# A change to a kernel

A Trainium2 kernel in raw Bass. Each change is traced through the code before it is run; then its result is given, and at the end why.

## The inputs

The reference program's inputs, by name, type and shape:

~~~text
x: float32 [128, 64, 128]
ctx_1024: float32 [128, 64, 128]
L0_xattn_Wk_w: float32 [128, 128]
L0_xattn_Wk_b: float32 [128]
L0_xattn_Wq_w: float32 [128, 128]
L0_xattn_Wq_b: float32 [128]
L0_xattn_Wv_w: float32 [128, 128]
L0_xattn_Wv_b: float32 [128]
L0_xattn_Wo_w: float32 [128, 128]
L0_xattn_Wo_b: float32 [128]
L0_ffn_qweights: int32 [6, 128, 128]
L0_ffn_scales: float32 [6, 128, 8]
L0_ffn_biases: float32 [6, 128]
L0_ffn_lora_a: float32 [6, 32, 128]
L0_ffn_lora_b: float32 [6, 128, 32]
L0_ffn_ln_gamma: float32 [3, 128]
L0_ffn_ln_beta: float32 [3, 128]
~~~

## The kernel

This version passes the check below. Parts that the changes do not touch are left out, as marked.

~~~python
from contextlib import ExitStack
import concourse.bass as bass
from concourse import mybir
F32 = mybir.dt.float32
F16 = mybir.dt.float16
BF16 = mybir.dt.bfloat16
I32 = mybir.dt.int32
ALU = mybir.AluOpType
ACT = mybir.ActivationFunctionType
AX_X = mybir.AxisListType.X
AX_XY = mybir.AxisListType.XY
BATCH, SEQ, D = 128, 64, 128
HEADS = 16
DH = D // HEADS
TOKENS = BATCH * SEQ
P = 128
TILE = P
CHUNK = 512
TPC = CHUNK // TILE
ADJ = 2
BANDS = HEADS // ADJ
NCHUNK = TOKENS // CHUNK
PPC = CHUNK // (2 * SEQ)
GROUPS = 4
SLOTS = HEADS // GROUPS
# ... lines 26 to 33 left out
STACK_DMAS = SLOTS + 2
ROW_BQ, ROW_BK, ROW_BV, ROW_BO = 0, 1, 2, 3
ROW_BL = 4
ROW_GAMMA = ROW_BL + NLIN
ROW_BETA = ROW_GAMMA + NBLK
# ... lines 39 to 45 stand in the diff
    ctx_t = ctx_in.rearrange("b s d -> (b s) d").rearrange("(c t p) d -> c p t d", t=TPC, p=P)
    out_t = out.rearrange("b s d -> (b s) d").rearrange("(c t p) d -> c p t d", t=TPC, p=P)
    x_pt = x.rearrange("b s d -> (b s) d").rearrange("(c t p) d -> p c t d", t=TPC, p=P)
    q_dram = nc.dram_tensor("q_parts", [NCHUNK, P, 2, 2 * CHUNK], F16, kind="Internal").ap()
    k_dram = nc.dram_tensor("k_parts", [NCHUNK, P, 2, CHUNK], F16, kind="Internal").ap()
    with ExitStack() as es:
# ... lines 52 to 57 left out
        ident = sb("ident", [P, P])
# ... lines 59 to 61 left out
        w_in = {k: sb("w_in_" + k, [P, P]) for k in "qkvo"}
# ... lines 63 to 70 left out
        wq_c = sb("wq_c", [P, P])
# ... lines 72 to 96 left out
        x_all = sb("x_all", [P, NCHUNK, TPC, D])
        ctx_sb = [sb(f"ctx_sb{i}", [P, TPC, D]) for i in range(2)]
# ... lines 99 to 113 left out
        att_t = [sb(f"att_t{i}", [P, 2, CHUNK // 2]) for i in range(2)]
# ... lines 115 to 125 left out
        wo_ps = ps("wo_ps", [P, CHUNK])
        work0 = ps("work0", [P, CHUNK])
        work1 = ps("work1", [P, CHUNK])
        bank = [score_ps[0][:, 0:CHUNK], score_ps[0][:, CHUNK:], score_ps[1][:, 0:CHUNK], score_ps[1][:, CHUNK:],
                att_ps[:, :], wo_ps[:, :], work0[:, :], work1[:, :]]
        s_wk_load = sem("s_wk_load")
# ... lines 132 to 138 left out
        s_wq = sem("s_wq")
# ... lines 140 to 144 left out
        s_tr = sem("s_tr")
        s_wready = sem("s_wready")
        s_pick = sem("s_pick")
        s_deq = sem("s_deq")
        s_lbt_ps = sem("s_lbt_ps")
        s_lbt = sem("s_lbt")
# ... lines 151 to 160 left out
        s_ctxin = [sem(f"s_ctxin{i}") for i in range(2)]
# ... lines 162 to 164 left out
        s_xln = sem("s_xln")
        s_xln_ps = sem("s_xln_ps")
# ... lines 167 to 175 left out
        h_xln, h_xln_ps, h_xln_t = sem("h_xln"), sem("h_xln_ps"), sem("h_xln_t")
        h_q_ps, h_q_hi, h_q_rest, h_q_lo = sem("h_q_ps"), sem("h_q_hi"), sem("h_q_rest"), sem("h_q_lo")
        h_stack, h_k_stack = sem("h_stack"), sem("h_k_stack")
# ... lines 179 to 182 left out
        s_wo = sem("s_wo")
# ... lines 184 to 204 left out
        def live(c):
            return not isinstance(c, int) or 0 <= c < NCHUNK
        def some(count):
            return not isinstance(count, int) or count > 0
        def band(head):
# ... lines 210 to 218 stand in the diff
            for c in range(2):
                body(c, c % 2, c // 2)
            with eng.Fori(1, 6) as i:
                body(2 * i, 0, i)
                body(2 * i + 1, 1, i)
            for c in range(12, NCHUNK + 2):
                body(c, c % 2, c // 2)
        def steps(eng, body):
            for t in range(FIRST_STEP, 8):
                body(t, t % 2)
            with eng.Fori(4, 7) as i:
                body(2 * i, 0)
                body(2 * i + 1, 1)
            for t in range(14, NCHUNK + STAGES - 1):
                body(t, t % 2)
        def layer_bank(i):
            return bank[4 + i // 4][:, P * (i % 4):P * (i % 4 + 1)]
        def half_columns(u):
            return slice(2 * TILE * u, 2 * TILE * (u + 1))
        def first_layer_bank(v, t, par):
            if v == 1 and isinstance(t, int) and t < FIRST_STEP:
                return bank[6 if t == 2 else 2]
            return bank[(5 if par else 2) if v == 1 else 3 - v]
# ... lines 242 to 245 left out
        def transpose_bank(v, t, par):
            if isinstance(t, int) and t < FIRST_STEP:
                return bank[3]
            return (None, bank[2 if par else 5], bank[4], bank[3])[v]
        def second_layer_bank(v, t):
            return bank[6] if isinstance(t, int) and t < FIRST_STEP else (None, bank[4], bank[3])[v]
        block = es.enter_context(nc.Block())
        @block.sync
        def _(sp):
            def store_q(k, par):
                sp.wait_ge(s_q_lo, k + 1)
                sp.dma_start(q_dram[k], parts[par][:, 0, :, :].rearrange("f l t -> f (l t)").unsqueeze(1)
                             .broadcast_to([P, 2, 2 * CHUNK])).then_inc(s_q_out, 16)
            def store_k(k, par):
                sp.wait_ge(s_k_lo, k + 1)
                sp.dma_start(k_dram[k], parts[par][:, 1, :, :]).then_inc(s_k_out, 16)
            def gather_q(k, par):
                sp.wait_ge(s_q_out, 16 * k)
                src = q_dram[k].rearrange("(g s j) a (l t) -> s (j a l) g t", g=GROUPS, s=SLOTS, l=2)
                for s in range(SLOTS):
                    r = ROWS_PER_SLOT * s
                    sp.dma_start(q_stack[par][r:r + ROWS_PER_SLOT, :, s % 2, :], src[s]).then_inc(s_stack[par], 16)
            def gather_k(k, par):
                sp.wait_ge(s_k_out, 16 * (k + 1))
                src = k_dram[k].rearrange("(g r) l t -> (r l) g t", g=GROUPS)
                for a in range(2):
                    sp.dma_start(k_stack[par][a:P:2, :, :], src).then_inc(s_stack[par], 16)
            def store_first_q(u, l, done):
                sp.wait_ge(done, 1)
                dst = q_dram[0].rearrange("f a (l t) -> f a l t", l=2)[:, :, l, half_columns(u)]
                src = parts[0][:, 0, l, half_columns(u)].unsqueeze(1).broadcast_to([P, 2, 2 * TILE])
                sp.dma_start(dst, src).then_inc(h_q_out[u], 16)
            def gather_first_q(u, stack):
                sp.wait_ge(h_q_out[u], 16 * 2)
                src = q_dram[0].rearrange("(g s j) a (l t) -> s (j a l) g t", g=GROUPS, s=SLOTS, l=2)
                for s in range(SLOTS):
                    r = ROWS_PER_SLOT * s
                    sp.dma_start(q_stack[0][r:r + ROWS_PER_SLOT, :, s % 2, half_columns(u)],
# ... lines 284 to 291 stand in the diff
                    sp.dma_start(w_in[k][:, :], src).then_inc(s_vo_load, 16)
                sp.dma_start(lb_in[:, :, :], lb.rearrange("l o r -> o l r")).then_inc(s_fload, 16)
                sp.dma_start(la_in[:, :, :], la.rearrange("l r d -> r l d")).then_inc(s_fload, 16)
                sp.dma_start(qw_in[:, :, :], qw.rearrange("l o d -> o l d")).then_inc(s_fload, 16)
                sp.dma_start(qs_in[:, :, :], qs.rearrange("l o s -> o l s")).then_inc(s_fload, 16)
                sp.dma_start(x_all[:, 2:4, :, :], x_pt[:, 2:4, :, :]).then_inc(s_xin[2], 16)
# ... lines 298 to 302 left out
                sp.wait_ge(s_const, 4)
                gather_first_q(0, h_stack)
                gather_first_q(1, s_stack[0])
                sp.wait_ge(s_ctx_ps, 1)
                sp.dma_start(ctx_sb[0][:, :, :], ctx_t[2]).then_inc(s_ctxin[0], 16)
                store_k(1, 1)
                store_q(1, 1)
                sp.wait_ge(s_ctx_ps, 2)
                sp.dma_start(ctx_sb[1][:, :, :], ctx_t[3]).then_inc(s_ctxin[1], 16)
                gather_k(1, 1)
                sp.wait_ge(s_const, 7)
                gather_q(1, 1)
            def chunk(c, par, half):
                if live(c + 2):
                    store_q(c + 2, par)
                if live(c + 4):
                    sp.wait_ge(s_ctx_ps, c + 3)
                    sp.dma_start(ctx_sb[par][:, :, :], ctx_t[c + 4]).then_inc(s_ctxin[par], 16)
                    sp.dma_start(x_all[:, c + 4, :, :], x_t[c + 4]).then_inc(s_xnext[par], 16)
                if live(c + 2):
                    sp.wait_ge(s_scores, PPC * (c + 1))
# ... lines 324 to 326 left out
            def step(t, par):
                k = t - 7
                if live(k):
                    sp.wait_ge(p_out, k + 1)
                    sp.dma_start(out_t[k], x_all[:, k, :, :]).then_inc(s_store, 16)
            prologue()
            chunks(sp, chunk)
            steps(sp, step)
            sp.wait_ge(s_store, 16 * NCHUNK)
        @block.gpsimd
        def _(pool):
            nc.gpsimd.memset(ident[:, :], 0.0).then_inc(s_const, 1)
            pool.wait_ge(s_const, 1)
            nc.gpsimd.affine_select(out=ident[:, :], in_=ident[:, :], compare_op=ALU.not_equal, fill=1.0, base=0,
# ... lines 341 to 346 left out
            def first_scale(k):
                pool.wait_ge(s_veps, k + 1)
                if some(k):
                    pool.wait_ge(s_xln, k)
                input_scale()
            def input_variance(k):
                pool.wait_ge(s_bn, k + 1)
                pool.wait_ge(s_xln, k)
# ... lines 355 to 367 left out
            def prologue():
                first_scale(0)
                pool.wait_ge(s_const, 2)
                nc.gpsimd.tensor_scalar(centre[:, :], ident[:, :], -1.0 / D, None, ALU.add).then_inc(s_const, 1)
# ... lines 372 to 377 left out
            def chunk(c, par, half):
                for p in range(PPC):
                    n = PPC * c + p
                    mc = c - (p == 0)
                    if live(mc):
                        m = n - 1
                        pool.wait_ge(s_rz, m + 1)
                        e = probs[(p - 1) % 4]
                        by_query = rz[(p - 1) % 4][:, :].unsqueeze(1).unsqueeze(3)
                        nc.gpsimd.tensor_tensor(e[:, :, :, :], e[:, :, :, :],
                                                by_query.broadcast_to([P, BANDS, SEQ, ADJ]),
# ... lines 389 to 395 stand in the diff
                                        ALU.pow).then_inc(p_rs[v], 1)
            def step(t, par):
                for v, k in ((3, t - 6), (2, t - 4)):
# ... lines 399 to 421 left out
            steps(pool, step)
        @block.vector
        def _(dve):
# ... lines 425 to 438 left out
            def centred_query_weights():
                dve.wait_ge(s_wq_load, 16)
                nc.vector.tensor_reduce(wq_sum[:, :], w_in["q"][:, :], AX_X, ALU.add).then_inc(s_wq, 1)
                dve.wait_ge(s_wq, 1)
                nc.vector.tensor_scalar(wq_mean[:, :], wq_sum[:, :], -2.0 / D, None, ALU.mult).then_inc(s_wq, 1)
                dve.wait_ge(s_wq, 2)
                nc.vector.tensor_scalar(wq_c[:, :], w_in["q"][:, :], 2.0, wq_mean[:, :], ALU.mult,
                                        ALU.add).then_inc(s_wq, 1)
            def identities():
                dve.wait_ge(s_const, 2)
                nc.vector.tensor_copy(ident_bf[:, :], ident[:, :]).then_inc(s_cast, 1)
                nc.vector.tensor_scalar(neg_ident[:, :], ident[:, :], -1.0, None, ALU.mult).then_inc(s_cast, 1)
            def pick_columns():
                dve.wait_ge(s_const, 2)
                nc.vector.tensor_tensor(pick_a[:, :], ident[:, 0:NROWS], ident[:, 32:32 + NROWS], ALU.add).then_inc(s_pick, 1)
# ... lines 454 to 456 left out
                nc.vector.tensor_tensor(pick[:, :], pick_a[:, :], ident[:, 64:64 + NROWS], ALU.add).then_inc(s_pick, 1)
# ... lines 458 to 460 left out
            def bias_columns():
                dve.wait_ge(s_row_load, 16 * 7)
                nc.vector.tensor_copy(rows_h[:, :].rearrange("p (h j) -> p h j", j=DH),
                                      rows[:, :].rearrange("p (j h) -> p h j", j=DH)).then_inc(s_wperm, 1)
# ... lines 465 to 480 left out
            def output_weights():
                dve.wait_ge(s_zero, 2)
                dve.wait_ge(s_vo_load, 16 * 2)
                wo_cols = w_in["o"][:, :].rearrange("p (j o u) -> p o u j", o=2, u=8)
# ... lines 485 to 494 left out
            def first_key_parts():
                dve.wait_ge(s_wready, 4)
# ... lines 497 to 512 left out
            def low_rank_rows():
                dve.wait_ge(s_lbt_ps, 2)
                nc.vector.tensor_copy(lb_t[:, 0:4, :].rearrange("r l p -> r (l p)"), bank[0][0:RANK, :])
                nc.vector.tensor_copy(lb_t[:, 4:NLIN, :].rearrange("r l p -> r (l p)"),
                                      bank[1][0:RANK, 0:2 * P]).then_inc(s_lbt, 1)
            def effective_weights():
                dve.wait_ge(s_deq, 2)
                dve.wait_ge(s_lora, 2)
                nc.vector.tensor_tensor(w_eff[:, 0:4, :], bank[4].rearrange("p (l d) -> p l d", d=D), w_deq[:, 0:4, :],
                                        ALU.add).then_inc(s_weff, 1)
                nc.vector.tensor_tensor(w_eff[:, 4:NLIN, :], bank[5][:, 0:2 * P].rearrange("p (l d) -> p l d", d=D),
                                        w_deq[:, 4:NLIN, :], ALU.add).then_inc(s_weff, 1)
                dve.wait_ge(s_weff, 1)
                nc.vector.tensor_reduce(fold[:, 0:1], w_eff[:, 0, :], AX_X, ALU.add).then_inc(s_fold, 1)
                dve.wait_ge(s_fold, 1)
                dve.wait_ge(s_wready, 4)
                nc.vector.tensor_tensor(fold[:, 1:2], cols[:, ROW_BL:ROW_BL + 1], fold[:, 0:1],
                                        ALU.subtract).then_inc(s_fold, 1)
                dve.wait_ge(s_fold, 2)
                nc.vector.tensor_scalar(fold[:, 2:3], fold[:, 1:2], 1.0 / D, None, ALU.mult).then_inc(s_fold, 1)
                dve.wait_ge(s_fold, 3)
                nc.vector.tensor_scalar(w_eff[:, 0, :], w_eff[:, 0, :], fold[:, 2:3], None,
                                        ALU.add).then_inc(s_weff, 1)
# ... lines 536 to 574 left out
                dve.wait_ge(p_mv[1], 2 * k + 2)
                nc.vector.scalar_tensor_tensor(ve2[1][:, lo:hi], ag[:, 1, :], 1.0 / D, ag[:, 3, :], ALU.mult,
                                               ALU.add).then_inc(p_st[1], 1)
            def prologue():
# ... lines 579 to 586 stand in the diff
                bias_parts()
# ... lines 588 to 594 stand in the diff
                    if live(c):
                        dve.wait_ge(s_scores, n + 1)
                        if some(n - 1):
                            dve.wait_ge(s_shifted, n - 1)
# ... lines 599 to 601 left out
                    if p == 1 and live(c + 3):
                        if not isinstance(c, int) or c + 3 >= 4:
# ... lines 604 to 613 left out
                        dve.wait_ge(s_zsum, m + 1)
                        nc.vector.reciprocal(rz[(p - 1) % 4][:, :], zsum[q][:, :]).then_inc(s_rz, 1)
                    if p == 3 and live(c - 2):
                        dve.wait_ge(s_wo, c - 1)
# ... lines 618 to 626 stand in the diff
                return ins
            def layer_stats(v, lo, src):
                for i in range(TPC):
                    ins = nc.vector.bn_stats(st2[v][:, lo + i, :], src[:, TILE * i:TILE * (i + 1)])
                return ins
            def step(t, par):
                if isinstance(t, int) and t <= FIRST_STEP:
                    dve.wait_ge(s_x2, t + 1 if t < FIRST_STEP else NCHUNK)
                if live(t) and isinstance(t, int) and t <= FIRST_STEP:
# ... lines 636 to 638 left out
                if live(t - 6):
                    dve.wait_ge(p_y[3], t - 5)
                    layer_stats(3, 0, bank[0]).then_inc(p_bn[3], 1)
                    combine_layer(3, t - 6)
                if live(t - 4):
                    dve.wait_ge(p_y[2], t - 3)
                    layer_stats(2, 0, bank[1]).then_inc(p_bn[2], 1)
# ... lines 646 to 651 left out
                if not isinstance(t, int) or (t >= FIRST_STEP and live(t + 1)):
                    input_stats(t + 1)
                for v, k in ((2, t - 5), (3, t - 7), (1, t - 3)):
                    if v == 3 and live(k):
                        dve.wait_ge(p_c[3], k + 1)
                        nc.vector.tensor_tensor(x_all[:, k, :, :], by_token(bank[6]), x_all[:, k, :, :],
                                                ALU.add).then_inc(p_out, 1)
                    elif live(k):
# ... lines 660 to 667 left out
            steps(dve, step)
        @block.scalar
        def _(act):
            def transposed(k, source, count):
                act.wait_ge(s_tr, count)
                nc.scalar.activation(w_t[k][:, :].rearrange("p (h j) -> p h j", j=DH),
                                     source[:, 0:P].rearrange("p (j h) -> p h j", j=DH), ACT.Copy).then_inc(s_wready, 1)
            def transposed_layers():
                act.wait_ge(s_lint_ps, 1)
                nc.scalar.activation(lin_t[:, 0:4, :].rearrange("p l d -> p (l d)"), bank[4], ACT.Copy).then_inc(s_lint, 4)
                act.wait_ge(s_lint_ps, 2)
                nc.scalar.activation(lin_t[:, 4:NLIN, :].rearrange("p l d -> p (l d)"), bank[5][:, 0:2 * P],
                                     ACT.Copy).then_inc(s_lint, 2)
            def normalised_input(k):
                act.wait_ge(s_rstd, k + 1)
                if some(k):
                    act.wait_ge(s_xln_ps, k)
                for t in range(TPC):
                    ins = nc.scalar.activation(xln[:, t, :], x_all[:, k, t, :], ACT.Copy, scale=half_rstd[:, t:t + 1])
                ins.then_inc(s_xln, 1)
            def context_columns(k, par):
                act.wait_ge(s_ctx_ps, k + 1)
                if some(k - 1):
                    act.wait_ge(s_v_ps, k - 1)
                nc.scalar.activation(ctx_tr[par][:, :], work1[:, :], ACT.Copy).then_inc(s_ctx_t, 1)
            def input_columns(k):
                act.wait_ge(s_xln_ps, k + 1)
                if some(k):
                    act.wait_ge(s_q_ps, k)
                nc.scalar.activation(xln_t[:, :], work0[:, :], ACT.Copy).then_inc(s_xln_t, 1)
            def q_high(k, par):
                act.wait_ge(s_q_ps, k + 1)
                if isinstance(k, int) and k == 2:
                    for u in range(2):
                        act.wait_ge(h_q_out[u], 16 * 2)
                elif some(k - 2):
                    act.wait_ge(s_q_out, 16 * (k - 2))
                nc.scalar.activation(parts[par][:, 0, 0, :], work0[:, :], ACT.Identity,
                                     bias=cols_h[:, ROW_BQ:ROW_BQ + 1]).then_inc(s_q_hi, 1)
            def q_low(k, par):
                act.wait_ge(s_q_rest, k + 1)
                nc.scalar.activation(parts[par][:, 0, 1, :], work0[:, :], ACT.Identity,
                                     bias=cols_h[:, ROW_BQ:ROW_BQ + 1]).then_inc(s_q_lo, 1)
            def k_high(k, par):
                act.wait_ge(s_k_ps, k + 1)
                if some(k - 1):
                    act.wait_ge(s_k_out, 16 * (k - 1))
                nc.scalar.activation(parts[par][:, 1, 0, :], work1[:, :], ACT.Identity,
                                     bias=cols_h[:, ROW_BK:ROW_BK + 1]).then_inc(s_k_hi, 1)
            def k_low(k, par):
                act.wait_ge(s_k_rest, k + 1)
                nc.scalar.activation(parts[par][:, 1, 1, :], work1[:, :], ACT.Identity,
                                     bias=cols_h[:, ROW_BK:ROW_BK + 1]).then_inc(s_k_lo, 1)
            def value_blocks(k, par):
                for b in range(2):
                    dst = v_diag[par][SEQ * b:SEQ * (b + 1), :].rearrange("p (u a e) -> p u a e", a=4, e=16)
                    ins = nc.scalar.activation(
                        dst[:, :, 0:4:3, DH * b:DH * (b + 1)],
# ... lines 726 to 739 stand in the diff
                for t in (2 * u, 2 * u + 1):
                    ins = nc.scalar.activation(xln[:, t, :], x_all[:, 0, t, :], ACT.Copy, scale=half_rstd[:, t:t + 1])
                ins.then_inc(done, 1)
            def first_columns(u, src, ready, done):
                act.wait_ge(ready, 1)
                nc.scalar.activation(xln_t[:, half_columns(u)], src[:, half_columns(u)], ACT.Copy).then_inc(done, 1)
# ... lines 746 to 749 left out
            def gather_first_k():
                act.wait_ge(s_k_out, 16)
                src = k_dram[0].rearrange("(g r) l t -> (r l) g t", g=GROUPS)
                for a in range(2):
                    act.dma_start(k_stack[0][a:P:2, :, :], src).then_inc(h_k_stack, 16)
# ... lines 755 to 787 stand in the diff
                    n = PPC * c + p
                    act.wait_ge(s_shifted, n + 1)
                    if some(n - 3):
                        act.wait_ge(s_pv, n - 3)
# ... lines 792 to 796 left out
                if isinstance(c, int) and c == 0:
                    act.wait_ge(s_v_ps, 1)
                    act.wait_ge(s_vzero, 2)
                    value_blocks(0, 0)
# ... lines 801 to 815 stand in the diff
                        act.wait_ge(s_wo, c - 2)
                    nc.scalar.activation(att_t[1 - par][:, :, :].rearrange("p o t -> p (o t)"), att_ps[:, :],
                                         ACT.Copy).then_inc(s_att_t, 1)
                if live(c):
                    exponentials(2)
# ... lines 821 to 827 stand in the diff
                    normalised_input(c + 3)
                if live(c + 1):
                    act.wait_ge(s_v_ps, c + 2)
# ... lines 831 to 837 stand in the diff
                    act.wait_ge(p_zt[v], k)
                for t in range(TPC):
                    ins = nc.scalar.activation(z[v][0][:, t, :], src[:, TILE * t:TILE * (t + 1)], ACT.Copy,
                                               scale=rs2[v][:, lo + t:lo + t + 1])
                ins.then_inc(p_z[v], 1)
            def step(t, par):
# ... lines 844 to 853 left out
                if live(t - 6):
                    normalise(3, t - 6, 0, t - 5, bank[0])
                gelu(1, t - 3)
                if live(t - 5):
                    if live(t - 6):
                        act.wait_ge(p_z[3], t - 5)
                    nc.scalar.activation(by_token(bank[0]), seed_rows(3), ACT.Copy).then_inc(p_seed3, 1)
                if live(t - 4):
                    normalise(2, t - 4, 0, t - 3, bank[1])
                if live(t - 3):
                    if live(t - 4):
                        act.wait_ge(p_z[2], t - 3)
                    elif isinstance(t, int) and t == 3:
                        act.wait_ge(s_seed, 4)
                        act.wait_ge(s_exp, PPC * NCHUNK)
                    nc.scalar.activation(by_token(bank[1]), seed_rows(2), ACT.Copy).then_inc(p_seed2, 1)
                if live(t - 1):
# ... lines 871 to 874 left out
                    nc.scalar.activation(h[0][(par - 1) % 2][:, :], bank[7], ACT.Identity,
# ... lines 876 to 880 left out
            steps(act, step)
        @block.tensor
        def _(pe):
            def value_and_output_weights():
                pe.wait_ge(s_vo_load, 16 * 2)
                nc.tensor.transpose(bank[2][:, 0:P], w_in["v"][:, :], ident[:, :]).then_inc(s_tr, 1)
                pe.wait_ge(s_wperm, 5)
                for o in range(2):
                    for b in range(2):
                        ins = nc.tensor.transpose(bank[4][:, P * (2 * o + b):P * (2 * o + b + 1)],
                                                  wo_split[:, o, b, :], ident[:, :])
                ins.then_inc(s_tr, 1)
            def low_rank_columns():
                pe.wait_ge(s_fload, 16 * 4)
                for i in range(NLIN):
                    ins = nc.tensor.transpose(bank[i // 4][0:RANK, P * (i % 4):P * (i % 4 + 1)], lb_in[:, i, :],
                                              ident[:, :])
                ins.then_inc(s_lbt_ps, 2)
            def low_rank_products():
                pe.wait_ge(s_lbt, 1)
                pe.wait_ge(s_wready, 6)
                pe.wait_ge(h_q_lo, 1)
                for i in range(NLIN):
                    ins = nc.tensor.matmul(layer_bank(i), lb_t[:, i, :], la_in[:, i, :], start=True, stop=True)
                ins.then_inc(s_lora, 2)
            def transpose_layers():
                pe.wait_ge(s_weff, 3)
                pe.wait_ge(s_const, 5)
                for i in range(0, NLIN, 2):
                    nc.tensor.matmul(layer_bank(i), w_eff[:, i, :], centre[:, :], start=True, stop=True)
                    ins = nc.tensor.transpose(layer_bank(i + 1), w_eff[:, i + 1, :], ident[:, :])
                    if i > 0:
                        ins.then_inc(s_lint_ps, 1)
# ... lines 914 to 917 left out
            def first_layer_rows():
                pe.wait_ge(s_neg_last, 1)
                pe.wait_ge(s_lint, NLIN)
                for v in range(2):
                    ins = nc.tensor.matmul(att_ps[:, P * v:P * (v + 1)], pick_row[:, 3 + v, :], bias3[:, :], start=v == 0,
                                           stop=v == 0, skip_group_check=True)
                nc.tensor.matmul(att_ps[:, P:2 * P], neg_last[:, :], lin_t[:, 4, :], start=False, stop=True,
                                 skip_group_check=True).then_inc(s_seed_ps, 1)
            def project_out(t, att):
                b, u = t % 2, t // 2
                for o in range(2):
                    ins = nc.tensor.matmul(wo_ps[:, TILE * t:TILE * (t + 1)], att[:, o, TILE * u:TILE * (u + 1)],
                                           wo_t[:, o, b, :], start=False, stop=o == 1, skip_group_check=True)
                return ins
            def scores(mp, mb):
                for grp in range(GROUPS):
                    for b in range(2):
                        q0, k0 = query0(mp, b), TILE * mp + SEQ * b
                        for r in range(2):
                            half_rows = slice(64 * r, 64 * (r + 1))
                            c0 = CHUNK * r + 2 * SEQ * grp
                            ins = nc.tensor.matmul(
                                score_ps[mp % 2][SEQ * b:SEQ * (b + 1), c0:c0 + 2 * SEQ],
                                k_stack[mb][half_rows, grp, k0:k0 + SEQ],
                                q_stack[mb][half_rows, grp, :, q0:q0 + SEQ],
                                start=grp == 0, stop=False, skip_group_check=True,
                                tile_position=(64 * r, SEQ * b))
                ins.then_inc(s_scores, 1)
            def transpose_context(par):
                dst = work1[:, :].rearrange("p (u v b k) -> p u b v k", u=2, v=2, b=2)
                for t in range(TPC):
                    ins = nc.tensor.transpose(dst[:, t // 2, t % 2], ctx_sb[par][:, t, :], ident[:, :])
                ins.then_inc(s_ctx_ps, 1)
            def transpose_input():
                for t in range(TPC):
                    ins = nc.tensor.transpose(work0[:, TILE * t:TILE * (t + 1)], xln[:, t, :], ident[:, :])
                ins.then_inc(s_xln_ps, 1)
            def project_q(k):
                pe.wait_ge(s_xln_t, k + 1)
                nc.tensor.matmul(work0[:, :], w_t["q"][:, :], xln_t[:, :], start=True, stop=False,
                                 skip_group_check=True).then_inc(s_q_ps, 1)
            def project_k(k, par):
                pe.wait_ge(s_ctx_t, k + 1)
                nc.tensor.matmul(work1[:, :], w_t["k"][:, :], ctx_tr[par][:, :], start=True, stop=False,
                                 skip_group_check=True).then_inc(s_k_ps, 1)
            def project_v(par):
                bias_rows(work0[:, :], 0, head_major=True)
                for q in range(PPC):
                    ins = nc.tensor.matmul(work0[:, TILE * q:TILE * (q + 1)], ctx_tr[par][:, TILE * q:TILE * (q + 1)],
                                           w_t["v"][:, :], start=False, stop=True, skip_group_check=True)
                ins.then_inc(s_v_ps, 1)
            def q_remainder(k, par):
                pe.wait_ge(s_q_hi, k + 1)
                nc.tensor.matmul(work0[:, :], neg_ident[:, :], parts[par][:, 0, 0, :], start=False, stop=True,
# ... lines 972 to 976 left out
            def keep_awake(count):
                for i in range(count):
                    nc.tensor.matmul(bank[6][:, 0:P], ident[:, :], ident[:, :], start=True, stop=True)
            def first_transposes(u, dst, ready, done):
                pe.wait_ge(ready, 1)
                for t in (2 * u, 2 * u + 1):
                    ins = nc.tensor.transpose(dst[:, TILE * t:TILE * (t + 1)], xln[:, t, :], ident[:, :])
                ins.then_inc(done, 1)
            def first_q(u, dst, ready, done):
                pe.wait_ge(ready, 1)
                nc.tensor.matmul(dst[:, half_columns(u)], w_t["q"][:, :], xln_t[:, half_columns(u)], start=True,
                                 stop=False, skip_group_check=True).then_inc(done, 1)
# ... lines 989 to 991 left out
                                 stop=True, skip_group_check=True).then_inc(done, 1)
            def prologue():
                pe.wait_ge(s_const, 2)
# ... lines 995 to 1040 stand in the diff
                    mc, mp = (c, p + 1) if p < 3 else (c + 1, 0)
                    if live(mc):
                        m = n + 1
                        mb = par if p < 3 else 1 - par
# ... lines 1045 to 1047 left out
                        elif isinstance(m, int) and m == 2:
                            pe.wait_ge(s_stack[0], 16 * SLOTS)
# ... lines 1050 to 1052 left out
                        scores(mp, mb)
                    if live(c):
                        pe.wait_ge(s_negmax, n + 1)
                        for o in range(2):
                            ins = nc.tensor.matmul(score_ps[p % 2][:, CHUNK * o:CHUNK * (o + 1)], ident_bf[:, :],
# ... lines 1058 to 1065 stand in the diff
                        transpose_context(par)
                    if p == 1 and live(c + 2):
                        project_q(c + 2)
                    if p == 2 and live(c + 2):
                        project_k(c + 2, par)
                    if p == 3 and live(c + 1):
                        if live(c + 2):
                            pe.wait_ge(s_q_lo, c + 3)
# ... lines 1074 to 1086 stand in the diff
                    mc, mp = (c, p - 2) if p >= 2 else (c - 1, p + 2)
                    if live(mc):
                        m = n - 2
                        mb = par if p >= 2 else 1 - par
# ... lines 1091 to 1108 left out
                    if p == 0 and live(c + 2):
                        pe.wait_ge(s_xln, c + 3)
                        pe.wait_ge(s_v, c + 1)
                        transpose_input()
                    if p == 1 and live(c + 2):
# ... lines 1114 to 1120 stand in the diff
                    ins = nc.tensor.transpose(dst[:, TILE * t:TILE * (t + 1)], z[v][i][:, t, :], ident[:, :])
                ins.then_inc(p_zt[v], 1)
            def first_layer(v, hk, dst):
                for t in range(TPC):
# ... lines 1125 to 1128 left out
            def step(t, par):
                if isinstance(t, int):
                    if t == 1:
                        pe.wait_ge(s_k_lo, NCHUNK)
                    elif t == 2:
                        pe.wait_ge(s_v, NCHUNK)
                    elif t == 3:
                        pe.wait_ge(s_exp, PPC * NCHUNK)
                    elif t == FIRST_STEP:
                        pe.wait_ge(s_x2, NCHUNK)
                for v, k in ((3, t - 6), (2, t - 4), (1, t - 2)):
# ... lines 1140 to 1143 left out
                    if live(k):
# ... lines 1145 to 1147 left out
                        elif v == 2:
                            pe.wait_ge(p_seed2, k + 1)
                        elif isinstance(t, int) and t <= FIRST_STEP:
                            if some(k):
                                pe.wait_ge(p_z[1], k)
                        elif live(t - 4):
# ... lines 1154 to 1161 left out
                if live(t - 1):
                    if some(t - 1):
                        pe.wait_ge(p_h[0], t - 1)
                    transpose_z(0, t - 1, bank[7], 1 - par)
                if live(t - 7):
# ... lines 1167 to 1170 left out
                    for i in range(TPC):
                        nc.tensor.matmul(bank[6][:, TILE * i:TILE * (i + 1)],
                                         h[2][1 - par][:, TILE * i:TILE * (i + 1)], ident[:, :], is_transpose=True,
                                         start=i == 0, stop=False, skip_group_check=True)
                for v, k in ((2, t - 5), (3, t - 7), (1, t - 3)):
                    if live(k):
                        pe.wait_ge(p_g[v], k + 1)
                        if v == 3:
                            for i in range(TPC):
                                ins = nc.tensor.matmul(bank[6][:, TILE * i:TILE * (i + 1)],
# ... lines 1181 to 1190 left out
            steps(pe, step)
# ... lines 1192 to 1209 left out
~~~

## The check

Each version is built for the chip and then run in the instruction-level simulator with its race detector on. The run must end, and the outputs must be finite and agree with the reference within bounds. A version can fail by a data race, a semaphore race, a deadlock, NaN or inf, wrong values, a read of memory that it has not written, or a refusal by the build. The simulator fills memory that was never written with NaN and refuses most reads of bytes that still belong to an earlier tile. The race detector takes semaphore waits and drains, with what follows from them, as order. Queue order serves between TensorE's matmuls and transposes, except in the row-tile case below; on another engine it does not order a compute instruction's write after an earlier compute instruction's read, whatever the distance. It also counts as data races, when nothing orders them, two engines on one PSUM bank and 32-partition quadrant, reads included; two matmuls from different row tiles of one tiling mode into one bank and quadrant; and two Pool instructions in which different Q7 cores both read or both write the same 16 partitions, the cores being counted from each operand's start partition. A wait on an engine's compute instruction covers its earlier compute instructions. Most reads of SBUF or PSUM bytes last written under another tensor's name are refused, padding included.

## Change 1, to the kernel above

~~~diff
--- before.py
+++ after.py
@@ -39,7 +39,10 @@
 NROWS = ROW_BETA + NBLK
 BIAS_ROWS = [ROW_BV, ROW_BO, ROW_BL, ROW_BL + 2, ROW_BL + 4]
 STAGES = 8
-EARLY = {0: (12, 3), 1: (13, 3), 2: (15, 0), 3: (16, 0), 4: (16, 2)}
+EARLY = {"PE": {0: (12, 3), 1: (13, 3), 2: (15, 0), 4: (16, 2)},
+         "DVE": {0: (12, 3), 1: (13, 3), 2: (15, 1), 3: (16, 0), 4: (16, 3)},
+         "ACT": {0: (12, 3), 1: (13, 3), 2: (15, 2), 3: (15, 3), 4: (16, 2)},
+         "POOL": {0: (12, 3), 1: (13, 3), 2: (15, 1), 3: (16, 0), 4: (16, 2)}}
 FIRST_STEP = 5
 def build(nc, x, ctx_in, wk, bk, wq, bq, wv, bv, wo, bo, qw, qs, qb, la, lb, gamma, beta, out):
     x_t = x.rearrange("b s d -> (b s) d").rearrange("(c t p) d -> c p t d", t=TPC, p=P)
@@ -210,9 +213,9 @@
             return GROUPS * (head // 2 % 2) + head // SLOTS
         def query0(pair, b):
             return 256 * (pair // 2) + SEQ * (pair % 2) + TILE * b
-        def early_steps(c, p, step):
+        def early_steps(eng, c, p, step):
             if isinstance(c, int):
-                for t, place in EARLY.items():
+                for t, place in EARLY[eng].items():
                     if place == (c, p):
                         step(t, t % 2)
         def chunks(eng, body):
@@ -284,8 +287,9 @@
                                  src[s][:, :, half_columns(u)]).then_inc(stack, 16)
             def prologue():
                 sp.dma_start(x_all[:, 0, :, :], x_t[0]).then_inc(s_xin[0], 16)
+                sp.dma_start(w_in["k"][:, :], wk).then_inc(s_wk_load, 16)
+                sp.dma_start(ctx_sb[0][:, :, :], ctx_t[0]).then_inc(s_ctxin[0], 16)
                 sp.dma_start(w_in["q"][:, :], wq).then_inc(s_wq_load, 16)
-                sp.dma_start(ctx_sb[0][:, :, :], ctx_t[0]).then_inc(s_ctxin[0], 16)
                 sp.dma_start(x_all[:, 1, :, :], x_t[1]).then_inc(s_xin[1], 16)
                 sp.dma_start(ctx_sb[1][:, :, :], ctx_t[1]).then_inc(s_ctxin[1], 16)
                 for k, src in (("v", wv), ("o", wo)):
@@ -389,7 +393,7 @@
                                                 ALU.mult).then_inc(s_probs, 1)
                     if p == 1 and live(c + 3):
                         input_variance(c + 3)
-                    early_steps(c, p, step)
+                    early_steps("POOL", c, p, step)
             def norm_scales(v, lo, hi, count):
                 pool.wait_ge(p_st[v], count)
                 nc.gpsimd.tensor_tensor(rs2[v][:, lo:hi], ve2[v][:, lo:hi], minus_half[:, lo:hi],
@@ -579,8 +583,8 @@
                 pick_columns()
                 identities()
                 next_input(0)
+                centred_query_weights()
                 bias_columns()
-                centred_query_weights()
                 first_key_parts()
                 next_input(1)
                 output_weights()
@@ -588,7 +592,6 @@
                 low_rank_rows()
                 dequantised_weights()
                 next_input(2)
-                effective_weights()
             def chunk(c, par, half):
                 for p in range(PPC):
                     n = PPC * c + p
@@ -618,9 +621,11 @@
                         nc.vector.tensor_tensor(x_all[:, c - 2, :, :],
                                                 wo_ps[:, :].rearrange("p (t d) -> p t d", t=TPC),
                                                 x_all[:, c - 2, :, :], ALU.add).then_inc(s_x2, 1)
-                    if isinstance(c, int) and c == 0 and p == 1:
+                    if isinstance(c, int) and c == 0 and p == 0:
+                        effective_weights()
+                    if isinstance(c, int) and c == 0 and p == 2:
                         first_layer_seeds()
-                    early_steps(c, p, step)
+                    early_steps("DVE", c, p, step)
             def input_stats(k):
                 for i in range(TPC):
                     ins = nc.vector.bn_stats(st2[1][:, i, :], x_all[:, k, i, :])
@@ -726,14 +731,13 @@
                         work0[SEQ * b:SEQ * (b + 1), :].rearrange("p (u s j) -> p u s j", s=2, j=DH), ACT.Copy)
                 ins.then_inc(s_v, 1)
             def bias_loads():
-                act.dma_start(w_in["k"][:, :], wk).then_inc(s_wk_load, 16)
                 for r, src in ((ROW_BQ, bq), (ROW_BK, bk), (ROW_BV, bv), (ROW_BO, bo)):
                     act.dma_start(rows[r:r + 1, :], src.rearrange("(a n) -> a n", a=1)).then_inc(s_row_load, 16)
                 act.dma_start(rows[ROW_BL:ROW_BL + NLIN, :], qb).then_inc(s_row_load, 16)
                 act.dma_start(rows[ROW_GAMMA:ROW_GAMMA + NBLK, :], gamma).then_inc(s_row_load, 16)
                 act.dma_start(rows[ROW_BETA:ROW_BETA + NBLK, :], beta).then_inc(s_row_load, 16)
             def bias_columns():
-                act.wait_ge(s_tr, 2)
+                act.wait_ge(s_tr, 3)
                 nc.scalar.activation(cols[:, :], bank[3][:, 0:NROWS], ACT.Copy).then_inc(s_wready, 1)
                 nc.scalar.activation(cols_h[:, :], bank[3][:, NROWS:2 * NROWS], ACT.Copy).then_inc(s_wready, 1)
             def first_input(u, done):
@@ -755,33 +759,33 @@
             def prologue():
                 bias_loads()
                 transposed("k", bank[1], 1)
-                context_columns(0, 0)
-                bias_columns()
                 act.wait_ge(s_rstd, 1)
                 first_input(0, h_xln)
-                transposed("q", bank[0], 3)
+                context_columns(0, 0)
+                transposed("q", bank[0], 2)
+                first_columns(0, wo_ps, h_xln_ps, h_xln_t)
+                bias_columns()
+                first_input(1, s_xln)
                 act.wait_ge(s_wready, 4)
-                first_columns(0, wo_ps, h_xln_ps, h_xln_t)
-                first_input(1, s_xln)
                 first_q_part(0, 0, wo_ps, h_q_ps, h_q_hi)
                 first_q_part(0, 1, wo_ps, h_q_rest, h_q_lo)
                 first_columns(1, work0, s_xln_ps, s_xln_t)
                 first_q_part(1, 0, work0, s_q_ps, s_q_hi)
                 first_q_part(1, 1, work0, s_q_rest, s_q_lo)
+                normalised_input(1)
                 gather_first_k()
-                normalised_input(1)
                 context_columns(1, 1)
+                input_columns(1)
+                k_high(1, 1)
+                q_high(1, 1)
+                k_low(1, 1)
+                q_low(1, 1)
                 transposed("v", bank[2], 4)
                 act.wait_ge(s_tr, 5)
                 nc.scalar.activation(wo_t[:, :, :, :].rearrange("p o b n -> p (o b n)"), bank[4],
                                      ACT.Copy).then_inc(s_wready, 1)
-                k_high(1, 1)
-                input_columns(1)
-                k_low(1, 1)
                 nc.scalar.activation(neg_last[:, :], cols[:, ROW_BL + 5:ROW_BL + 6].broadcast_to([P, P]), ACT.Copy,
                                      scale=-1.0).then_inc(s_neg_last, 1)
-                q_high(1, 1)
-                q_low(1, 1)
                 normalised_input(2)
             def chunk(c, par, half):
                 def exponentials(p):
@@ -801,15 +805,15 @@
                 if live(c + 2):
                     context_columns(c + 2, par)
                     input_columns(c + 2)
-                if isinstance(c, int) and c == 0:
-                    transposed_layers()
-                early_steps(c, 0, step)
+                early_steps("ACT", c, 0, step)
                 if live(c):
                     exponentials(1)
                 if live(c + 2):
                     q_high(c + 2, par)
                     q_low(c + 2, par)
-                early_steps(c, 1, step)
+                if isinstance(c, int) and c == 0:
+                    transposed_layers()
+                early_steps("ACT", c, 1, step)
                 if live(c - 1):
                     act.wait_ge(s_pv, PPC * c)
                     if some(c - 2):
@@ -821,7 +825,7 @@
                 if live(c + 2):
                     k_high(c + 2, par)
                     k_low(c + 2, par)
-                early_steps(c, 2, step)
+                early_steps("ACT", c, 2, step)
                 if live(c):
                     exponentials(3)
                 if live(c + 3):
@@ -831,7 +835,7 @@
                     if live(c - 1):
                         act.wait_ge(s_pv, PPC * c)
                     value_blocks(c + 1, 1 - par)
-                early_steps(c, 3, step)
+                early_steps("ACT", c, 3, step)
             def normalise(v, k, lo, count, src):
                 act.wait_ge(p_rs[v], count)
                 if some(k):
@@ -995,46 +999,47 @@
                 keep_awake(6)
                 pe.wait_ge(s_wk_load, 16)
                 nc.tensor.transpose(bank[1][:, 0:P], w_in["k"][:, :], ident[:, :]).then_inc(s_tr, 1)
+                keep_awake(2)
                 pe.wait_ge(s_ctxin[0], 16)
                 transpose_context(0)
+                pe.wait_ge(s_wq, 3)
+                nc.tensor.transpose(bank[0][:, 0:P], wq_c[:, :], ident[:, :]).then_inc(s_tr, 1)
+                first_transposes(0, wo_ps, h_xln, h_xln_ps)
                 pe.wait_ge(s_wperm, 1)
                 nc.tensor.transpose(bank[3][:, 0:NROWS], rows[:, :], ident[0:NROWS, 0:NROWS])
                 nc.tensor.transpose(bank[3][:, NROWS:2 * NROWS], rows_h[:, :],
                                     ident[0:NROWS, 0:NROWS]).then_inc(s_tr, 1)
-                pe.wait_ge(s_wq, 3)
-                nc.tensor.transpose(bank[0][:, 0:P], wq_c[:, :], ident[:, :]).then_inc(s_tr, 1)
                 pe.wait_ge(s_wready, 1)
                 project_k(0, 0)
-                first_transposes(0, wo_ps, h_xln, h_xln_ps)
+                pe.wait_ge(s_wready, 2)
+                first_q(0, wo_ps, h_xln_t, h_q_ps)
+                first_transposes(1, work0, s_xln, s_xln_ps)
                 pe.wait_ge(s_cast, 2)
                 k_remainder(0, 0)
-                pe.wait_ge(s_wready, 4)
-                first_q(0, wo_ps, h_xln_t, h_q_ps)
-                first_transposes(1, work0, s_xln, s_xln_ps)
                 first_q_remainder(0, wo_ps, h_q_hi, h_q_rest)
                 first_q(1, work0, s_xln_t, s_q_ps)
                 pe.wait_ge(s_ctxin[1], 16)
                 pe.wait_ge(s_k_lo, 1)
                 transpose_context(1)
                 first_q_remainder(1, work0, s_q_hi, s_q_rest)
+                value_and_output_weights()
                 low_rank_columns()
-                value_and_output_weights()
-                project_k(1, 1)
                 pe.wait_ge(s_xln, 2)
                 pe.wait_ge(s_q_lo, 1)
                 transpose_input()
+                project_k(1, 1)
+                project_q(1)
                 k_remainder(1, 1)
-                project_q(1)
-                low_rank_products()
                 q_remainder(1, 1)
+                pe.wait_ge(h_k_stack, 16 * 2)
+                pe.wait_ge(h_stack, 16 * SLOTS)
+                pe.wait_ge(s_lbt, 1)
+                scores(0, 0)
                 pe.wait_ge(s_pick, 2 + len(BIAS_ROWS))
                 pe.wait_ge(s_split, 7)
                 pe.wait_ge(s_q_lo, 2)
+                pe.wait_ge(s_wready, 5)
                 project_v(0)
-                pe.wait_ge(h_k_stack, 16 * 2)
-                pe.wait_ge(h_stack, 16 * SLOTS)
-                scores(0, 0)
-                transpose_layers()
             def chunk(c, par, half):
                 for p in range(PPC):
                     n = PPC * c + p
@@ -1058,8 +1063,13 @@
                                                    negmax[p % 2][:, :].unsqueeze(1).broadcast_to([P, 8, SEQ]),
                                                    start=False, stop=True, skip_group_check=True)
                         ins.then_inc(s_shifted, 1)
-                    if isinstance(c, int) and c == 0 and p == 1:
-                        first_layer_rows()
+                    if isinstance(c, int) and c == 0:
+                        if p == 0:
+                            low_rank_products()
+                        elif p == 1:
+                            transpose_layers()
+                        elif p == 2:
+                            first_layer_rows()
                     if p == 0 and live(c + 2):
                         pe.wait_ge(s_ctxin[par], 16 * (half + 2))
                         pe.wait_ge(s_k_lo, c + 2)
@@ -1074,13 +1084,20 @@
                         else:
                             pe.wait_ge(s_v, c + 1)
                         project_v(1 - par)
+                    if isinstance(c, int) and c == NCHUNK - 1 and p == 3:
+                        step(3, 1)
                     if p == 3 and live(c - 1):
                         pe.wait_ge(s_att_t, c)
                         if some(c - 1):
                             pe.wait_ge(s_x2, c - 1)
                         bias_rows(wo_ps[:, :], 1)
                         project_out(0, att_t[1 - par])
-                    if p < 3 and live(c - 2):
+                    if isinstance(c, int) and c == NCHUNK:
+                        if p == 0:
+                            for t in range(1, TPC):
+                                ins = project_out(t, att_t[par])
+                            ins.then_inc(s_wo, 1)
+                    elif p < 3 and live(c - 2):
                         ins = project_out(p + 1, att_t[par])
                         if p == 2:
                             ins.then_inc(s_wo, 1)
@@ -1114,7 +1131,7 @@
                         q_remainder(c + 2, par)
                     if p == 2 and live(c + 2):
                         k_remainder(c + 2, par)
-                    early_steps(c, p, step)
+                    early_steps("PE", c, p, step)
             def transpose_z(v, k, dst, i=0):
                 pe.wait_ge(p_z[v], k + 1)
                 for t in range(TPC):
~~~

### Trace

1. The hunks, in order.
 - `EARLY` becomes a table per engine. PE has no entry for step 3; the others get their own places.
 - `early_steps` gains `eng`.
 - SP prologue: `w_in["k"]` is loaded here (s_wk_load), and ctx 0 goes before wq.
 - POOL: the call gains `"POOL"`.
 - DVE prologue: `centred_query_weights` goes before `bias_columns`; `effective_weights` leaves for chunk 0, p 0; `first_layer_seeds` goes from p 1 to p 2.
 - ACT: `bias_loads` loses wk, `bias_columns` waits s_tr 3, the prologue is reordered, and `transposed_layers` goes after q_low(2).
 - PE prologue: reordered, with `keep_awake(2)` on bank 6; `scores(0,0)` precedes `project_v(0)`.
 - PE chunk: the three layer steps go to chunk 0, p 0/1/2; `step(3, 1)` goes to (15,3); the `project_out` calls of chunk 14 for tiles 1 to 3 are gathered at (16,0).

2. Banks: 0,1 are score_ps[0]; 2,3 are score_ps[1]; 4 att_ps, 5 wo_ps, 6 work0, 7 work1. NCHUNK is 8192/512 = 16.

3. Do the s_tr and s_wready counts still name the right data? The PE order for s_tr is now k 1, q 2, rows 3, v 4, o 5. ACT waits 1, `transposed("q", bank[0], 2)`, `s_tr, 3`, 4, 5. s_wready, all on ACT, is k 1, q 2, cols 3, cols_h 4, v 5, wo 6. `first_q` waits 2, ACT's parts wait 4, `project_v` waits 5, `low_rank_products` waits 6. All agree. `w_in["k"]` is still read behind `pe.wait_ge(s_wk_load, 16)`.

4. Is there a cycle in the first part of the prologue?
 - The PE runs k, context 0 and q (s_wq 3, which DVE now makes before `bias_columns`), then first_transposes(0) (h_xln), then rows (s_wperm 1).
 - ACT gives h_xln before `context_columns`, then takes q, first_columns(0), bias_columns and first_input(1).
 - `project_k(0,0)` needs s_ctx_t 1, given before q. first_transposes(1) needs s_xln 1, and everything ahead of it on ACT is fed by earlier PE work, except s_rstd 1, which comes from POOL.
 - k_remainder(0) follows the DVE's first_key_parts, which needs s_wready 4; ACT makes that from the rows transpose.
 No cycle.

5. Second part.
 - normalised_input(1) waits s_xln_ps 1, given by first_transposes(1), so `xln` is free.
 - transpose_input waits s_xln 2 and s_q_lo 1.
 - input_columns(1) waits s_xln_ps 2 and s_q_ps 1.
 - The PE issues project_k, project_q, k_remainder, q_remainder; ACT issues k_high, q_high, k_low, q_low. Each wait is fed by an earlier instruction on the other side.
 - `gather_first_k` needs s_k_out 16, whose store stands in lines left out. ACT has already finished both q halves that SP may store ahead of it.

6. Does `scores(0,0)` overwrite banks 0,1 while DVE reads the low-rank columns? `pe.wait_ge(s_lbt, 1)` stands directly before it, and that increment is on the second copy, so both reads are covered. scores(1,0) writes banks 2,3: ACT's reads of cols (3) and v (2) end by s_wready 5, waited before project_v. Its r=0 and r=1 matmuls go to different banks (`c0 = CHUNK * r + ...`), so row tiles do not share one.

7. Chunk 0, p 0. low_rank_products writes banks 4 and 5. s_wready 6 covers ACT's wo read of bank 4; h_q_lo 1 covers the first-half reads of bank 5. It follows shift 0, which needs negmax 1, which DVE makes before effective_weights. effective_weights waits s_lora 2. No cycle.

8. p 1. negmax 2 comes after effective_weights on DVE, which is fed from p 0. transpose_layers waits s_weff 3, covering the DVE reads of banks 4 and 5. It precedes project_q(2), on which ACT's q_high(2) waits; ACT then reaches transposed_layers. s_lint_ps gets 1 at i=2 and 2 at i=4, as waited.

9. p 2. first_layer_rows waits `s_lint, NLIN`, so bank 4 is read out. ACT needs only PE p 1 for that. DVE at p 2 needs s_scores 3 (from PE p 1) and zsum 2 (from exp 1), then waits s_seed_ps. No cycle.

10. Suspicion: the value product m=0 writes att_ps at this same p 2, after first_layer_rows. What makes it wait for DVE's seed read of bank 4? Before the change, negmax 3 came after the seeds on DVE, so shift 2 already ordered it; now negmax 3 precedes the seeds. An explicit wait in the product would be needed, and its lines 1091 to 1108 are left out. s_seed exists as a signal, waited by ACT with 4. The printed lines do not show a missing wait, so this stays a risk, not a finding.

11. The tail, step 2: PE (15,0), DVE and POOL (15,1), ACT (15,2). The PE's step needs ACT step 1 at (13,3) and s_v 16; its k = t-3 is not live, so it waits on no gelu. Then DVE, POOL and ACT follow in that order. It closes.

12. Step 3: does the PE at (15,3) hang on others?
 - It waits `s_exp, PPC * NCHUNK` = 64. Shift 63 is issued above it, and exp 63 needs s_pv 60, from product 59 at (15,1). Met.
 - It waits p_g[1], from gelu(1,0) in ACT step 3 at (15,3), directly after exp 63.
 - What ACT step 3 normalises depends on DVE and POOL step 3 at (16,0). DVE reaches that through (15,3), which waits s_wo 14, given at PE (15,2), and through zsum 64 at (16,0), from exp 63. POOL needs rz 64.
 - None of these needs PE work later than step 3; ACT's wait `s_pv, PPC * c` of c=16 comes after its step 3.
 No cycle appears in the printed lines.

13. Banks of step 3: 2, 3, 6, 7. Exp 63 was the last reader of 2 and 3, covered by s_exp 64; no later score is written. Banks 4 and 5, still used by products and projections, are not among them. ACT's seed into bank 1 waits s_exp 64 too.

14. Step 4: PE, ACT and POOL (16,2), DVE (16,3). DVE p 3 waits s_wo 15. The old spread would give this at PE (16,2), still before the step; now `ins.then_inc(s_wo, 1)` comes at (16,0). att_t[par] at c=16 is att_t[0], which c=15 wrote as att_t[1-1]: right chunk. The `elif` keeps p 1 and 2 from repeating tiles 2 and 3. At (16,3) bias_rows waits s_x2 15, made by DVE before its step 4. s_wo reaches 16 at c=17. Closed.

15. `keep_awake(2)` writes bank 6 before first_transposes(1); no other engine has read it yet, and on the PE the queue order serves.

16. Weighing: counts, banks and cross-engine order hold wherever printed. The riskiest new access is the step 3 matmul into banks 2 and 3 at (15,3), closed by the wait on s_exp 64. The remaining doubt is the seed read of bank 4 before the first value product, whose waits are unseen; if they were missing, a data race would come first. The forecast is a pass.

Verdict before the run: it passes the check (chance of passing: 71 in 100).

### Result

The version passed the check. It also gave the right result on a Trainium2 chip.

## Why change 1 passed

A near version failed with a data race:

~~~text
PsumBankConflict: PSUM bank conflict (core 0): PE WRITE(score_ps0) and the earlier DVE READ(score_ps0) both use PSUM bank 0, partitions 0-31, and nothing orders them: the earlier instruction is DVE instruction #55 and engine PE is only synchronized with DVE instructions through #37.
Prior Instruction I-863 : DVE TensorCopy wait:S[s_lbt_ps]>=2 out=[dt.float32@lb_t_set:[[768, 32], [1, 512]]] in=[dt.float32@score_ps0_set:[[1024, 32], [1, 512]]] 
[cut]
~~~

From that version to this one:

~~~diff
--- before.py
+++ after.py
@@ -590,7 +590,7 @@
                 output_weights()
                 bias_parts()
+                low_rank_rows()
                 dequantised_weights()
                 next_input(2)
-                low_rank_rows()
             def chunk(c, par, half):
                 for p in range(PPC):
@@ -1034,4 +1034,5 @@
                 pe.wait_ge(h_k_stack, 16 * 2)
                 pe.wait_ge(h_stack, 16 * SLOTS)
+                pe.wait_ge(s_lbt, 1)
                 scores(0, 0)
                 pe.wait_ge(s_pick, 2 + len(BIAS_ROWS))
~~~

The easiest place to break is `scores(0, 0)`. It writes `score_ps[0]`, which is banks 0 and 1, and DVE's `low_rank_rows` reads those banks as `bank[0][0:RANK, :]` and `bank[1][0:RANK, 0:2 * P]`.

In the passing kernel, `low_rank_products` ran in the PE prologue before the scores, and its own `pe.wait_ge(s_lbt, 1)` protected them. The change moves that call into chunk 0, after `scores(0, 0)`, so its wait now comes too late.

The new `pe.wait_ge(s_lbt, 1)` directly before `scores(0, 0)` restores the order. `s_lbt` is raised by the second copy, and under the check's rule a wait on an engine's compute instruction covers its earlier compute instructions.

The near version lacked that line. Its message names the pair: a PE write of `score_ps0` against DVE instruction #55, the `TensorCopy` waiting `S[s_lbt_ps]>=2`, with PE synchronized only through #37. The other difference, `low_rank_rows` standing earlier, lets DVE release PE sooner; the wait with the old position was not run.

The rule comes from the message and agrees with the Trainium skill's PSUM page: two engines on one bank and quadrant must be ordered, reads included.

The trace in hindsight. The forecast was right. Step 6 decided it: it asked about exactly the pair that the near version's message names, and closed it with the new wait and the increment on the second copy.

Step 10 rested on left-out lines for the value product's wait on the bank 4 seed read. Step 9's wait on `s_seed_ps`, step 5's first key store and parts of steps 11 and 12 also rested on lines not printed. The simulator pass settles step 10's doubt for the race detector and the no-cycle claims of steps 4, 5, 7 to 9, 11 and 12 for this build; the right result on a chip is a separate observation.

To carry over. When a block that carries a semaphore wait is moved later in an engine's stream, check whether instructions it used to precede relied on that wait, here the first write into PSUM banks another engine was still reading, and whether the wait was put back in front of them.
